# A change to a kernel

A Trainium2 kernel in Tile for eight cores. Each change is traced through the code before it is run; then its result is given, and at the end why.

## The inputs

From the reference program:

~~~python
kernel_name = 'mk_prb_d1_jaxref_r4_f7141c'
~~~

The reference program's inputs, by name, type and shape, before any split over the cores:

~~~text
L0_attn_input_tensor: bfloat16 [8, 512, 256]
L0_attn_ln_gamma: bfloat16 [256]
L0_attn_ln_beta: bfloat16 [256]
L0_attn_W_in: bfloat16 [256, 1160]
L0_attn_b_in: bfloat16 [1160]
L0_attn_A_log: bfloat16 [8]
L0_attn_D_skip: bfloat16 [8]
L0_attn_dt_bias: bfloat16 [8]
L0_attn_W_out: bfloat16 [512, 256]
L0_attn_b_out: bfloat16 [256]
L0_ffn_Wq: bfloat16 [256, 256]
L0_ffn_bq: bfloat16 [256]
L0_ffn_Wk: bfloat16 [256, 256]
L0_ffn_bk: bfloat16 [256]
L0_ffn_Wv: bfloat16 [256, 256]
L0_ffn_bv: bfloat16 [256]
L0_ffn_Wo: bfloat16 [256, 256]
L0_ffn_bo: bfloat16 [256]
L0_ffn_router_w: bfloat16 [256, 1]
L0_ffn_router_b: bfloat16 [1]
L0_ffn_W1: bfloat16 [4, 256, 1024]
L0_ffn_b1: bfloat16 [4, 1024]
L0_ffn_W2: bfloat16 [4, 1024, 256]
L0_ffn_b2: bfloat16 [4, 256]
L0_ffn_ln1_g: bfloat16 [256]
L0_ffn_ln1_b: bfloat16 [256]
L0_ffn_ln2_g: bfloat16 [256]
L0_ffn_ln2_b: bfloat16 [256]
~~~

## The kernel

This version passes the check below.

~~~python
from concourse import bass, mybir
from concourse.bass import MemoryType
from concourse.libnrt import PhysicalAddress, physical_to_logical_core_id
from concourse.replica_groups import get_dma_mask_from_physical
BF = mybir.dt.bfloat16
F32 = mybir.dt.float32
F16 = mybir.dt.float16
I32 = mybir.dt.int32
ACT = mybir.ActivationFunctionType
OP = mybir.AluOpType
AX = mybir.AxisListType
EPS = 1e-5
def input_shard_spec():
    return {"L0_attn_input_tensor": (("core_a", "core_b", "hbm"), None, None)}
def bc(ap, dim, n):
    s = list(ap.shape)
    return ap.unsqueeze(dim).broadcast_to(s[:dim] + [n] + s[dim:])
def to_rank0(arm):
    rank = arm.logical % 8
    chip = arm.pa.phys - arm.pa.phys % 8
    (dst,) = [c for c in range(chip, chip + 8) if physical_to_logical_core_id(c, arm.node_id_4) == arm.logical - rank]
    pa = PhysicalAddress.from_phys(dst, node_id=arm.node_id_4)
    return rank, pa, (0xFFFF if rank == 0 else get_dma_mask_from_physical(arm.pa.phys, dst))
def kernel(tc, ins, outs):
    nc = tc.nc
    V, S, T, G = nc.vector, nc.scalar, nc.tensor, nc.gpsimd
    A = {k[8:]: v for k, v in ins.items() if k.startswith("L0_attn_")}
    F = {k[7:]: v for k, v in ins.items() if k.startswith("L0_ffn_")}
    x_in = A["input_tensor"]
    pid = nc.partition_id(engines=[mybir.EngineType.SP, mybir.EngineType.Pool])
    import contextlib
    es = contextlib.ExitStack()
    with es:
        cst = es.enter_context(tc.tile_pool(name="cst", bufs=1))
        sm = es.enter_context(tc.tile_pool(name="sm", bufs=2))
        hp = es.enter_context(tc.tile_pool(name="hp", bufs=2))
        es_m = contextlib.ExitStack()
        es_a = contextlib.ExitStack()
        pha = es_a.enter_context(tc.tile_pool(name="pha", bufs=1))
        wk = es_a.enter_context(tc.tile_pool(name="wk", bufs=2))
        def ct(shape, dt, name):
            return cst.tile(shape, dt, name=name, tag=name)
        def at(shape, dt, name):
            return pha.tile(shape, dt, name=name, tag=name)
        one_bf = ct([128, 128], BF, "one_bf")
        V.memset(one_bf[:], 1.0)
        ident = ct([128, 128], BF, "ident")
        G.affine_select(out=ident[:], in_=one_bf[:], pattern=[[-1, 128]], compare_op=OP.is_equal, fill=0.0, base=0, channel_multiplier=1)
        hm = ct([128, 8], F32, "hm")
        V.memset(hm[:], 1.0)
        G.affine_select(out=hm[:], in_=hm[:], pattern=[[-16, 8]], compare_op=OP.is_ge, fill=0.0, base=0, channel_multiplier=1)
        G.affine_select(out=hm[:], in_=hm[:], pattern=[[16, 8]], compare_op=OP.is_ge, fill=0.0, base=15, channel_multiplier=-1)
        hmx = ct([128, 2], F32, "hmx")
        nhalf = ct([128, 8], F32, "nhalf")
        V.memset(nhalf[:], -0.5)
        epst = ct([128, 1], F32, "epst")
        V.memset(epst[:], EPS)
        eidx = ct([128, 4, 2], F32, "eidx")
        for e in range(4):
            G.memset(eidx[:, e, :], float(e))
        x_sb = ct([128, 4, 256], BF, "x_sb")
        def load_w(name, src, eng, kd, n):
            t = (at if name in ("win", "wq", "wkk", "wv", "wout") else ct)([128, kd, n], BF, name)
            eng.dma_start(out=t[:], in_=src.rearrange("(k p) n -> p k n", p=128))
            return t
        vr = ct([8, 128], BF, "vr")
        def row(r, src, n):
            nc.sync.dma_start(out=vr[r:r + n, :], in_=src.rearrange("(r c) -> r c", c=128))
        def bcast(name, src, n):
            t = ct([128, n], BF, name)
            nc.sync.dma_start(out=t[:], in_=bc(src, 0, 128))
            return t
        for tb in range(4):
            (nc.sync if tb % 2 == 0 else nc.scalar).dma_start(out=x_sb[:, tb, :], in_=x_in[0, tb * 128:(tb + 1) * 128, :])
        wq = load_w("wq", F["Wq"][:, :], nc.scalar, 2, 256)
        wkk = load_w("wkk", F["Wk"][:, :], nc.scalar, 2, 256)
        row(4, F["bq"][:], 2)
        row(6, F["bk"][:], 2)
        row(0, A["ln_gamma"][:], 2)
        row(2, A["ln_beta"][:], 2)
        win = at([128, 2, 1160], BF, "win")
        nc.sync.dma_start(out=win[:, :, 1024:1160], in_=A["W_in"][:, 1024:1160].rearrange("(k p) n -> p k n", p=128))
        vrb = ct([2, 128], BF, "vrb")
        nc.sync.dma_start(out=vrb[0:1, :], in_=A["b_in"][1024:1152].unsqueeze(0))
        nc.sync.dma_start(out=vrb[1:2, 0:64], in_=A["b_in"][1088:1152].unsqueeze(0))
        nc.sync.dma_start(out=vrb[1:2, 64:128], in_=A["b_in"][1024:1088].unsqueeze(0))
        dtb_b = bcast("dtb_b", A["dt_bias"][:], 8)
        binc_b = bcast("binc_b", A["b_in"][1024:1160], 136)
        alog_b = bcast("alog_b", A["A_log"][:], 8)
        vr2 = ct([32, 128], BF, "vr2")
        bv_b = bcast("bv_b", F["bv"][:], 256)
        wv = load_w("wv", F["Wv"][:, :], nc.sync, 2, 256)
        nc.sync.dma_start(out=win[:, :, 512:1024], in_=A["W_in"][:, 512:1024].rearrange("(k p) n -> p k n", p=128))
        dsk_b = bcast("dsk_b", A["D_skip"][:], 8)
        bin_b = bcast("bin_b", A["b_in"][512:1024], 512)
        brow = ct([128, 1024], BF, "brow")
        G.memset(brow[:], 0.0)
        nc.sync.dma_start(out=brow[0:1, 0:512], in_=A["b_in"][0:512].unsqueeze(0))
        nc.sync.dma_start(out=win[:, :, 0:512], in_=A["W_in"][:, 0:512].rearrange("(k p) n -> p k n", p=128))
        wo = load_w("wo", F["Wo"][:, :], nc.sync, 2, 256)
        wout = load_w("wout", A["W_out"][:, :], nc.sync, 4, 256)
        nc.sync.dma_start(out=brow[0:1, 512:768], in_=F["bo"][:].unsqueeze(0))
        nc.sync.dma_start(out=brow[0:1, 768:1024], in_=A["b_out"][:].unsqueeze(0))
        nc.sync.dma_start(out=brow[1:2, 768:1024], in_=F["ln2_b"][:].unsqueeze(0))
        g1_b = bcast("g1_b", F["ln1_g"][:], 256)
        b1l_b = bcast("b1l_b", F["ln1_b"][:], 256)
        g2_b = bcast("g2_b", F["ln2_g"][:], 256)
        rw_b = bcast("rw_b", F["router_w"].rearrange("a b -> (a b)"), 256)
        nc.sync.dma_start(out=vr2[:], in_=F["b1"].rearrange("e (r c) -> (e r) c", c=128))
        rb_b = bcast("rb_b", F["router_b"][:], 1)
        b2r = ct([128, 1024], BF, "b2r")
        G.memset(b2r[:], 0.0)
        b2d = ct([8, 2, 256], BF, "b2d")
        G.memset(b2d[:], 0.0)
        for q in range(2):
            nc.sync.dma_start(out=b2d[q * 4:q * 4 + 4, q, :], in_=F["b2"][:, :])
        nc.sync.dma_start(out=b2r[0:1, :], in_=F["b2"].rearrange("e n -> (e n)").unsqueeze(0))
        w1 = ct([128, 4, 2, 1024], BF, "w1")
        w2 = ct([128, 4, 8, 256], BF, "w2")
        for e in range(4):
            nc.sync.dma_start(out=w1[:, e], in_=F["W1"][e].rearrange("(k p) n -> p k n", p=128))
            nc.sync.dma_start(out=w2[:, e], in_=F["W2"][e].rearrange("(k p) n -> p k n", p=128))
        S.preload_act_table_set("natural_log_exp_and_others")
        one_h = ct([128, 128], F16, "one_h")
        G.memset(one_h[:], 1.0)
        row0 = ct([128, 128], BF, "row0")
        G.affine_select(out=row0[:], in_=one_bf[:], pattern=[[0, 128]], compare_op=OP.is_ge, fill=0.0, base=0, channel_multiplier=-1)
        row1 = ct([128, 128], BF, "row1")
        G.affine_select(out=row1[:], in_=one_bf[:], pattern=[[0, 128]], compare_op=OP.is_ge, fill=0.0, base=1, channel_multiplier=-1)
        tri_bf = ct([128, 128], BF, "tri_bf")
        G.affine_select(out=tri_bf[:], in_=one_bf[:], pattern=[[1, 128]], compare_op=OP.is_ge, fill=0.0, base=0, channel_multiplier=-1)
        tri_h = ct([128, 128], F16, "tri_h")
        G.affine_select(out=tri_h[:], in_=one_h[:], pattern=[[1, 128]], compare_op=OP.is_ge, fill=0.0, base=0, channel_multiplier=-1)
        u_h = ct([128, 128], F16, "u_h")
        G.affine_select(out=u_h[:], in_=one_h[:], pattern=[[-1, 128]], compare_op=OP.is_gt, fill=0.0, base=0, channel_multiplier=1)
        psA = es_a.enter_context(tc.tile_pool(name="psA", bufs=4, space=MemoryType.PSUM))
        psS = es_a.enter_context(tc.tile_pool(name="psS", bufs=2, space=MemoryType.PSUM))
        def pA(dt=F32, n=512):
            return psA.tile([128, n], dt, name="pA", tag="pA")
        def warm(n):
            wm = pA()
            for i in range(n):
                T.matmul(wm[:, 0:128], lhsT=one_bf[:], rhs=one_bf[:], start=True, stop=True)
        warm(44)
        man = {mybir.EngineType.PE, mybir.EngineType.Activation}
        es_m.enter_context(tc.manual_schedule(engines=man | {mybir.EngineType.DVE}))
        xst = ct([128, 4, 6], F32, "xst")
        mv = ct([128, 4, 2], F32, "mv")
        rs = ct([128, 2, 4], F32, "rs")
        ve = ct([128, 2, 4], F32, "ve")
        for i in range(2):
            b = slice(2 * i, 2 * i + 2)
            for tb in (2 * i, 2 * i + 1):
                V.bn_stats(out=xst[:, tb, :], in_=x_sb[:, tb, :])
            for tb in (2 * i, 2 * i + 1):
                V.bn_aggr(out=mv[:, tb, :], in_=xst[:, tb, :])
            V.tensor_scalar(out=ve[:, 0, b], in0=mv[:, b, 1], scalar1=EPS, scalar2=None, op0=OP.add)
            V.scalar_tensor_tensor(out=ve[:, 1, b], in0=ve[:, 0, b], scalar=EPS, in1=mv[:, b, 1], op0=OP.mult, op1=OP.add)
            S.activation(out=ve[:, :, b], in_=ve[:, :, b], func=ACT.Ln)
            S.activation(out=rs[:, :, b], in_=ve[:, :, b], func=ACT.Exp, scale=-0.5)
        xn = ct([128, 4, 256], F32, "xn")
        xnb = at([128, 4, 256], BF, "xnb")
        nmb = at([128, 4, 256], BF, "nmb")
        for i in range(4):
            V.tensor_scalar(out=xnb[:, i, :], in0=x_sb[:, i, :], scalar1=mv[:, i, 0:1], scalar2=rs[:, 0, i:i + 1], op0=OP.subtract, op1=OP.mult)
        def do_nmb(i):
            V.tensor_scalar(out=nmb[:, i, :], in0=x_sb[:, i, :], scalar1=mv[:, i, 0:1], scalar2=rs[:, 1, i:i + 1], op0=OP.subtract, op1=OP.mult)
        V.tensor_reduce(out=hmx[:], in_=hm[:].rearrange("p (i j) -> p j i", j=2), axis=AX.X, op=OP.add)
        do_nmb(0)
        xT = at([128, 2, 512], BF, "xT")
        uT = at([128, 2, 512], BF, "uT")
        pts = [pA(BF, 1024) for _ in range(2)]
        for tb in range(4):
            for kd in range(2):
                T.transpose(pts[kd][:, tb * 128:(tb + 1) * 128], xnb[:, tb, kd * 128:(kd + 1) * 128], ident[:])
        S.copy(out=xT[:, 0, :], in_=pts[0][:, 0:512])
        V.tensor_copy(out=xT[:, 1, :], in_=pts[1][:, 0:512])
        vc = ct([128, 10], F32, "vc")
        pt = pA(BF, 1024)
        T.transpose(pt[:, 0:8], vr[:], ident[0:8, 0:8])
        V.tensor_copy(out=vc[:, 0:8], in_=pt[:, 0:8])
        b1c = ct([128, 32], F32, "b1c")
        def do_b1c():
            pt = pA(BF, 1024)
            T.transpose(pt[:, 0:32], vr2[:], ident[0:32, 0:32])
            V.tensor_copy(out=b1c[:], in_=pt[:, 0:32])
        bq4 = ct([128, 2], F32, "bq4")
        V.tensor_scalar(out=bq4[:], in0=vc[:, 4:6], scalar1=0.25, scalar2=None, op0=OP.mult)
        qT = at([128, 2, 512], BF, "qT")
        kz = at([128, 2, 2, 512], BF, "kz")
        bkm = ct([128, 2, 2], F32, "bkm")
        for j in range(2):
            V.tensor_scalar(out=bkm[:, j, :], in0=vc[:, 6:8], scalar1=hmx[:, j:j + 1], scalar2=None, op0=OP.mult)
        vaug = at([128, 4, 16, 17], BF, "vaug")
        G.memset(vaug[:, :, :, 16:17], 1.0)
        def proj_fm(w, m):
            p = pA()
            for kd in range(2):
                T.matmul(p[:], lhsT=w[:, kd, m * 128:(m + 1) * 128], rhs=xT[:, kd, :], start=(kd == 0), stop=(kd == 1))
            return p
        def do_q(m):
            p = proj_fm(wq, m)
            if m == 0:
                for c in (slice(0, 256), slice(256, 512)):
                    S.activation(out=qT[:, m, c], in_=p[:, c], func=ACT.Identity, bias=bq4[:, m:m + 1], scale=0.25)
            else:
                V.tensor_scalar(out=qT[:, m, :], in0=p[:], scalar1=0.25, scalar2=bq4[:, m:m + 1], op0=OP.mult, op1=OP.add)
        def do_k(m):
            p = proj_fm(wkk, m)
            def mask(j, c=slice(0, 512)):
                V.tensor_scalar(out=kz[:, j, m, c], in0=p[:, c], scalar1=hmx[:, j:j + 1], scalar2=bkm[:, j, m:m + 1], op0=OP.mult, op1=OP.add)
            mask(0, slice(0, 256))
            mask(0, slice(256, 512))
            return lambda: mask(1)
        def do_v(kb):
            p = pA()
            for kd in range(2):
                T.matmul(p[:, 0:256], lhsT=xT[:, kd, kb * 128:(kb + 1) * 128], rhs=wv[:, kd, :], start=(kd == 0), stop=(kd == 1))
            src = p[:, 0:256].rearrange("p (h d) -> p h d", d=16)
            V.tensor_tensor(out=vaug[:, kb, :, 0:16], in0=src, in1=bv_b[:].rearrange("p (h d) -> p h d", d=16), op=OP.add)
        def do_uT():
            for kd in range(2):
                pt = pA(BF, 1024)
                for tb in range(4):
                    T.transpose(pt[:, tb * 128:(tb + 1) * 128], nmb[:, tb, kd * 128:(kd + 1) * 128], ident[:])
                V.tensor_scalar(out=uT[:, kd, :], in0=pt[:, 0:512], scalar1=vc[:, kd:kd + 1], scalar2=vc[:, 2 + kd:3 + kd], op0=OP.mult, op1=OP.add)
        for i in range(4):
            G.tensor_scalar(out=xn[:, i, :], in0=x_sb[:, i, :], scalar1=mv[:, i, 0:1], scalar2=rs[:, 0, i:i + 1], op0=OP.subtract, op1=OP.mult)
        btm = at([128, 4, 128], BF, "btm")
        G.memset(btm[:, :, 64:128], 0.0)
        dtp = ct([128, 4, 8], F32, "dtp")
        dbias = ct([128, 8], F32, "dbias")
        dI = at([128, 8, 128], BF, "dI")
        G.tensor_tensor(out=dI[:], in0=bc(ident[:], 1, 8), in1=bc(dsk_b[:], 2, 128), op=OP.mult)
        aneg = ct([128, 8], F32, "aneg")
        dab = ct([128, 32], F32, "dab")
        dtv = ct([128, 4, 8], F32, "dtv")
        dtf = dtp[:].rearrange("p a b -> p (a b)")
        dta = ct([128, 4, 8], F16, "dta")
        dtt = ct([128, 4, 8], F32, "dtt")
        dec = ct([128, 3, 4, 8], F32, "dec")
        def do_dt():
            S.activation(out=aneg[:], in_=alog_b[:], func=ACT.Exp)
            ps = []
            for tb in range(4):
                p = pA()
                for kd in range(2):
                    T.matmul(p[:, 0:136], lhsT=uT[:, kd, tb * 128:(tb + 1) * 128], rhs=win[:, kd, 1024:1160], start=(kd == 0), stop=(kd == 1))
                ps.append(p)
            for tb in range(4):
                V.tensor_tensor(out=dtp[:, tb, :], in0=ps[tb][:, 128:136], in1=dbias[:], op=OP.add)
            for tb in range(4):
                V.tensor_tensor(out=btm[:, tb, 0:64], in0=ps[tb][:, 0:64], in1=binc_b[:, 0:64], op=OP.add)
            V.scalar_tensor_tensor(out=dab[:], in0=dtf, scalar=-1.0, in1=dtf, op0=OP.mult, op1=OP.min)
            S.activation(out=dab[:], in_=dab[:], func=ACT.Exp)
            S.activation(out=dab[:], in_=dab[:], func=ACT.Ln, bias=1.0)
        def do_dt2():
            V.scalar_tensor_tensor(out=dtv[:].rearrange("p a b -> p (a b)"), in0=dtf, scalar=0.0, in1=dab[:], op0=OP.max, op1=OP.add)
            V.tensor_tensor(out=dtt[:], in0=dtv[:], in1=bc(aneg[:], 1, 4), op=OP.mult)
            V.tensor_scalar(out=dta[:], in0=dtt[:], scalar1=-1.0, scalar2=-60000.0, op0=OP.mult, op1=OP.max)
        def do_dec():
            pd = pA()
            dflat = dta[:].rearrange("p a b -> p (a b)")
            T.matmul(pd[:, 0:32], lhsT=tri_h[:], rhs=dflat, start=True, stop=True)
            T.matmul(pd[:, 32:64], lhsT=u_h[:], rhs=dflat, start=True, stop=True)
            T.matmul(pd[:, 64:96], lhsT=one_h[:], rhs=dflat, start=True, stop=True)
            S.preload_act_table_set("exp_and_others")
            S.activation(out=dec[:].rearrange("p a b c -> p (a b c)"), in_=pd[:, 0:96], func=ACT.Exp)
        attn = ct([128, 4, 256], BF, "attn")
        aT = ct([128, 2, 512], BF, "aT")
        x1 = ct([128, 4, 256], F32, "x1")
        x1T = ct([128, 2, 512], BF, "x1T")
        keys = ct([128, 4], F32, "keys")
        msk = ct([128, 4, 4], F32, "msk")
        l1 = ct([128, 4, 2], F32, "l1")
        rs1 = ct([128, 4], F32, "rs1")
        def ln1_t(half, ps):
            pt = ps(BF, 1024)
            for kd in range(2):
                for q in range(2):
                    c = (kd * 2 + q) * 128
                    T.transpose(pt[:, c:c + 128], attn[:, half * 2 + q, kd * 128:(kd + 1) * 128], ident[:])
            V.tensor_copy(out=aT[:, :, half * 256:(half + 1) * 256], in_=pt[:, 0:512].rearrange("p (k t) -> p k t", k=2))
        def ln1_w(tb, ps):
            p = ps()
            T.matmul(p[:, 0:256], lhsT=row0[:], rhs=brow[:, 512:768], start=True, stop=False)
            for kd in range(2):
                T.matmul(p[:, 0:256], lhsT=aT[:, kd, tb * 128:(tb + 1) * 128], rhs=wo[:, kd, :], start=False, stop=(kd == 1))
            V.tensor_tensor(out=x1[:, tb, :], in0=p[:, 0:256], in1=xn[:, tb, :], op=OP.add)
            st = sm.tile([128, 6], F32, name="st", tag="st")
            V.bn_stats(out=st[:], in_=x1[:, tb, :])
            V.bn_aggr(out=l1[:, tb, :], in_=st[:])
        def rstd(dst, mvs, on_act):
            v2 = sm.tile([128, 1], F32, name="v2", tag="v2")
            if on_act:
                S.activation(out=v2[:], in_=mvs, func=ACT.Ln, bias=epst[:, 0:1])
                S.activation(out=dst, in_=v2[:], func=ACT.Exp, scale=-0.5)
            else:
                V.tensor_scalar(out=v2[:], in0=mvs, scalar1=EPS, scalar2=None, op0=OP.add)
                G.tensor_tensor(out=dst, in0=v2[:], in1=nhalf[:, 0:1], op=OP.pow)
        def ln1_n(tb):
            V.scalar_tensor_tensor(out=x1[:, tb, :], in0=x1[:, tb, :], scalar=l1[:, tb, 0:1], in1=g1_b[:], op0=OP.subtract, op1=OP.mult)
            x1b = sm.tile([128, 256], BF, name="x1b", tag="x1b")
            V.scalar_tensor_tensor(out=x1b[:], in0=x1[:, tb, :], scalar=rs1[:, tb:tb + 1], in1=b1l_b[:], op0=OP.mult, op1=OP.add)
            G.tensor_scalar(out=x1[:, tb, :], in0=x1[:, tb, :], scalar1=rs1[:, tb:tb + 1], scalar2=None, op0=OP.mult)
            G.tensor_tensor(out=x1[:, tb, :], in0=x1[:, tb, :], in1=b1l_b[:], op=OP.add)
            return x1b
        def ln1_x(half, ps, x1bs, on_act):
            pt = ps(BF, 1024)
            for q in range(2):
                for kd in range(2):
                    c = (kd * 2 + q) * 128
                    T.transpose(pt[:, c:c + 128], x1bs[q][:, kd * 128:(kd + 1) * 128], ident[:])
            dst = x1T[:, :, half * 256:(half + 1) * 256]
            src = pt[:, 0:512].rearrange("p (k t) -> p k t", k=2)
            if on_act:
                S.copy(out=dst, in_=src)
            else:
                V.tensor_copy(out=dst, in_=src)
        def router(half):
            for tb in (half * 2, half * 2 + 1):
                kj = sm.tile([128, 256], F32, name="kj", tag="kj")
                V.scalar_tensor_tensor(out=kj[:], in0=x1[:, tb, :], scalar=1.0, in1=rw_b[:], op0=OP.mult, op1=OP.mult, accum_out=keys[:, tb:tb + 1])
            hs = slice(half * 2, half * 2 + 2)
            kk = sm.tile([128, 2], F32, name="kk", tag="kk")
            V.tensor_scalar(out=kk[:], in0=keys[:, hs], scalar1=rb_b[:, 0:1], scalar2=None, op0=OP.add)
            ki = sm.tile([128, 2], I32, name="ki", tag="ki")
            kf = sm.tile([128, 2], F32, name="kf", tag="kf")
            gt = sm.tile([128, 2], F32, name="gt", tag="gt")
            V.tensor_copy(out=ki[:], in_=kk[:])
            V.tensor_copy(out=kf[:], in_=ki[:])
            V.tensor_tensor(out=gt[:], in0=kf[:], in1=kk[:], op=OP.is_gt)
            V.tensor_tensor(out=ki[:], in0=kf[:], in1=gt[:], op=OP.subtract)
            V.tensor_scalar(out=ki[:], in0=ki[:], scalar1=3, scalar2=None, op0=OP.bitwise_and)
            V.tensor_copy(out=kf[:], in_=ki[:])
            V.tensor_tensor(out=msk[:, :, hs], in0=bc(kf[:], 1, 4), in1=eidx[:], op=OP.is_equal)
            mb = sm.tile([128, 2, 4], BF, name="mb", tag="mb")
            V.tensor_tensor(out=mb[:], in0=bc(kf[:], 2, 4), in1=eidx[:].rearrange("p e q -> p q e"), op=OP.is_equal)
            return mb
        def b2_t(mb, ps):
            pt = ps(BF, 1024)
            T.transpose(pt[0:8, 0:128], mb[:].rearrange("p q e -> p (q e)"), ident[:])
            mT = sm.tile([8, 128], BF, name="mT", tag="mT")
            V.tensor_copy(out=mT[:], in_=pt[0:8, 0:128])
            return mT
        def b2_x(half, mT, ps):
            p = ps()
            T.matmul(p[:], lhsT=mT[:], rhs=b2d[:].rearrange("p q n -> p (q n)"), start=True, stop=True)
            xv = x1[:, half * 2:half * 2 + 2, :].rearrange("p q n -> p (q n)")
            V.tensor_tensor(out=xv, in0=p[:], in1=xv, op=OP.add)
        act_q = []
        def flush(n=99):
            for _ in range(min(n, len(act_q))):
                act_q.pop(0)()
        wcb = at([128, 2, 128], BF, "wcb")
        G.tensor_copy(out=wcb[:, :, 0:64], in_=win[:, :, 1088:1152])
        G.tensor_copy(out=wcb[:, :, 64:128], in_=win[:, :, 1024:1088])
        bT = at([128, 512], BF, "bT")
        cT = at([128, 512], BF, "cT")
        G.memset(bT[64:128, :], 0.0)
        def do_vcb():
            pt = pA(BF, 1024)
            T.transpose(pt[:, 0:2], vrb[:], ident[0:2, 0:2])
            V.tensor_copy(out=vc[:, 8:10], in_=pt[:, 0:2])
        def do_bc():
            p = pA()
            for kd in range(2):
                T.matmul(p[:], lhsT=win[:, kd, 1024:1152], rhs=uT[:, kd, :], start=(kd == 0), stop=(kd == 1))
            V.tensor_scalar(out=bT[0:64, :], in0=p[0:64, :], scalar1=vc[0:64, 8:9], scalar2=None, op0=OP.add)
            p = pA()
            for kd in range(2):
                T.matmul(p[:], lhsT=wcb[:, kd, :], rhs=uT[:, kd, :], start=(kd == 0), stop=(kd == 1))
            V.tensor_scalar(out=cT[:], in0=p[:], scalar1=vc[:, 9:10], scalar2=None, op0=OP.add)
        xs = at([128, 4, 512], BF, "xs")
        sz = at([128, 4, 512], BF, "sz")
        dtx = at([128, 4, 512], BF, "dtx")
        dtxe = at([128, 4, 512], BF, "dtxe")
        ded = ct([128, 4, 8], F32, "ded")
        def hv(ap):
            return ap.rearrange("p (h d) -> p h d", d=64)
        def do_xs(tb):
            if tb == 0:
                V.tensor_tensor(out=ded[:], in0=dec[:, 1], in1=dtv[:], op=OP.mult)
            p = pA()
            for kd in range(2):
                T.matmul(p[:], lhsT=uT[:, kd, tb * 128:(tb + 1) * 128], rhs=win[:, kd, 512:1024], start=(kd == 0), stop=(kd == 1))
            V.tensor_tensor(out=xs[:, tb, :], in0=p[:], in1=bin_b[:], op=OP.add)
            G.tensor_tensor(out=hv(dtx[:, tb, :]), in0=hv(xs[:, tb, :]), in1=bc(dtv[:, tb, :], 2, 64), op=OP.mult)
            G.tensor_tensor(out=hv(dtxe[:, tb, :]), in0=hv(xs[:, tb, :]), in1=bc(ded[:, tb, :], 2, 64), op=OP.mult)
        def do_z(tb):
            p = pA()
            T.matmul(p[:], lhsT=row0[:], rhs=brow[:, 0:512], start=True, stop=False)
            for kd in range(2):
                T.matmul(p[:], lhsT=uT[:, kd, tb * 128:(tb + 1) * 128], rhs=win[:, kd, 0:512], start=False, stop=(kd == 1))
            def post():
                th = wk.tile([128, 512], BF, name="th", tag="th")
                S.activation(out=th[:], in_=p[:], func=ACT.Tanh, scale=0.5)
                V.scalar_tensor_tensor(out=sz[:, tb, :], in0=th[:], scalar=1.0, in1=p[:], op0=OP.add, op1=OP.mult)
            act_q.append(post)
        yT = at([128, 4, 512], BF, "yT")
        ss = {"bf": None, "f": None}
        drs = {}
        def do_dr(c):
            drs[c] = wk.tile([128, 8, 128], F16, name="dr", tag="dr")
            G.tensor_tensor(out=drs[c][:], in0=bc(tri_h[:], 1, 8), in1=bc(dta[:, c, :], 2, 128), op=OP.mult)
        gms = {}
        Ls = {}
        Ms = {}
        ys = {}
        def do_gm(c):
            cs = slice(c * 128, (c + 1) * 128)
            pg = pA()
            T.matmul(pg[:, 0:128], lhsT=bT[:, cs], rhs=cT[:, cs], start=True, stop=True)
            gms[c] = wk.tile([128, 128], BF, name="gm", tag="gm")
            V.tensor_tensor(out=gms[c][:], in0=pg[:, 0:128], in1=tri_bf[:], op=OP.mult)
        def do_L(c, hh):
            if hh == 0:
                Ls[c] = wk.tile([128, 8, 128], BF, name="L", tag="L")
                Ms[c] = wk.tile([128, 8, 128], BF, name="M", tag="M")
            L, M = Ls[c], Ms[c]
            pl = pA()
            T.matmul(pl[:], lhsT=u_h[:], rhs=drs[c][:, hh * 4:hh * 4 + 4, :].rearrange("p a b -> p (a b)"), start=True, stop=True)
            def post():
                S.activation(out=L[:, hh * 4:hh * 4 + 4, :].rearrange("p a b -> p (a b)"), in_=pl[:], func=ACT.Exp)
                V.tensor_tensor(out=M[:, hh * 4:hh * 4 + 4, :], in0=L[:, hh * 4:hh * 4 + 4, :], in1=bc(gms[c][:], 1, 4), op=OP.mult)
            act_q.append(post)
        yis = {}
        def do_yi(c):
            pi = pA()
            T.matmul(pi[:], lhsT=cT[:, c * 128:(c + 1) * 128], rhs=ss["bf"][:], start=True, stop=True)
            yis[c] = wk.tile([128, 512], BF, name="yi", tag="yi")
            V.tensor_tensor(out=hv(yis[c][:]), in0=hv(pi[:]), in1=bc(dec[:, 0, c, :], 2, 64), op=OP.mult)
        def do_y(c):
            py = pA()
            for h in range(8):
                hs = slice(h * 64, (h + 1) * 64)
                T.matmul(py[:, hs], lhsT=Ms[c][:, h, :], rhs=dtx[:, c, hs], start=True, stop=False)
                T.matmul(py[:, hs], lhsT=dI[:, h, :], rhs=xs[:, c, hs], start=False, stop=True)
            y = ys[c] = wk.tile([128, 512], BF, name="y", tag="y")
            if c == 0:
                V.tensor_tensor(out=y[:], in0=py[:], in1=sz[:, c, :], op=OP.mult)
            else:
                V.tensor_tensor(out=y[:], in0=py[:], in1=yis[c][:], op=OP.add)
                G.tensor_tensor(out=y[:], in0=y[:], in1=sz[:, c, :], op=OP.mult)
        def do_yT(c):
            pt = pA(BF, 1024)
            for j in range(4):
                T.transpose(pt[:, j * 128:(j + 1) * 128], ys[c][:, j * 128:(j + 1) * 128], ident[:])
            dst = yT[:, :, c * 128:(c + 1) * 128]
            src = pt[:, 0:512].rearrange("p (j t) -> p j t", j=4)
            if c < 2:
                V.tensor_scalar(out=dst, in0=src, scalar1=0.5, scalar2=None, op0=OP.mult)
            else:
                act_q.append(lambda: S.mul(out=dst, in_=src, mul=0.5))
        def do_state(c):
            ps = pA()
            T.matmul(ps[:], lhsT=btm[:, c, :], rhs=dtxe[:, c, :], start=True, stop=True)
            nf = wk.tile([128, 512], F32, name="st_f", tag="st_f")
            nb = wk.tile([128, 512], BF, name="st_bf", tag="st_bf")
            if ss["f"] is None:
                V.tensor_copy(out=nf[:], in_=ps[:])
            else:
                tmp = wk.tile([128, 512], F32, name="sttmp", tag="sttmp")
                G.tensor_tensor(out=hv(tmp[:]), in0=hv(ss["f"][:]), in1=bc(dec[:, 2, c, :], 2, 64), op=OP.mult)
                V.tensor_tensor(out=nf[:], in0=tmp[:], in1=ps[:], op=OP.add)
            G.tensor_copy(out=nb[:], in_=nf[:])
            ss["f"], ss["bf"] = nf, nb
        base = ct([128, 4, 256], F32, "base")
        xx = at([128, 4, 256], F32, "xx")
        def do_xx(i):
            G.tensor_tensor(out=xx[:, i, :], in0=x_sb[:, i, :], in1=xn[:, i, :], op=OP.add)
        def do_base(tb):
            p = pA()
            T.matmul(p[:, 0:256], lhsT=row1[:], rhs=brow[:, 768:1024], start=True, stop=False)
            for j in range(4):
                T.matmul(p[:, 0:256], lhsT=yT[:, j, tb * 128:(tb + 1) * 128], rhs=wout[:, j, :], start=False, stop=(j == 3))
            do_xx(tb)
            if tb == 0:
                V.tensor_tensor(out=base[:, tb, :], in0=p[:, 0:256], in1=xx[:, tb, :], op=OP.add)
                return
            def post():
                S.copy(out=base[:, tb, :], in_=p[:, 0:256])
                G.tensor_tensor(out=base[:, tb, :], in0=base[:, tb, :], in1=xx[:, tb, :], op=OP.add)
            act_q.append(post)
        o_sb = ct([128, 4, 2, 4, 2], F32, "o_rz")
        ptp = es_a.enter_context(tc.tile_pool(name="ptp", bufs=6))
        lim = ct([128, 2, 2], F32, "lim")
        bad = ct([128, 2], F32, "bad")
        badb = ct([128, 2], BF, "badb")
        bint = ct([1, 1], I32, "bint")
        def check_z(half):
            z = o_sb[:, half * 2:half * 2 + 2].rearrange("p a b c d -> p (a b c d)")
            V.tensor_reduce(out=lim[:, half, 0:1], in_=z, axis=AX.X, op=OP.max)
            V.tensor_reduce(out=lim[:, half, 1:2], in_=z, axis=AX.X, op=OP.min)
            V.tensor_scalar(out=bad[:, half:half + 1], in0=lim[:, half, 1:2], scalar1=1e-30, scalar2=None, op0=OP.is_lt)
            V.scalar_tensor_tensor(out=badb[:, half:half + 1], in0=lim[:, half, 0:1], scalar=1e20, in1=bad[:, half:half + 1], op0=OP.is_gt, op1=OP.add)
        def flag():
            pz = pA()
            for half in range(2):
                T.matmul(pz[0:1, 0:1], lhsT=one_bf[:, 0:1], rhs=badb[:, half:half + 1], start=(half == 0), stop=(half == 1))
            V.tensor_copy(out=bint[:], in_=pz[0:1, 0:1])
        def do_scores(half, m, j, kp):
            sc = [psS.tile([128, 2, 2, 256], F32, name="sc", tag="sc") for _ in range(2)]
            for k2 in range(2):
                kb = kp * 2 + k2
                for i in range(4):
                    r = slice(32 * i, 32 * i + 32)
                    T.matmul(sc[i // 2][:, i % 2, k2, :], lhsT=kz[r, j, m, kb * 128:(kb + 1) * 128], rhs=qT[r, m, half * 256:(half + 1) * 256], start=True, stop=True)
            pts = []
            for a in range(2):
                pt = ptp.tile([128, 2, 2, 256], BF, name="pt", tag="pt")
                S.activation(out=pt[:], in_=sc[a][:], func=ACT.Exp)
                pts.append(pt)
                if a == 0:
                    flush(1)
            flush()
            return pts
        def do_pv(half, m, j, pts):
            op = pA()
            o = op[:, 0:136].rearrange("p (q i c) -> p q i c", q=2, i=4)
            for i in range(4):
                for q in range(2):
                    for kb in range(4):
                        T.matmul(o[:, q, i, :], lhsT=pts[kb // 2][i // 2][:, i % 2, kb % 2, q * 128:(q + 1) * 128], rhs=vaug[:, kb, m * 8 + 2 * i + j, :], start=(kb == 0), stop=(kb == 3))
            qs = slice(half * 2, half * 2 + 2)
            rz = o_sb[:, qs, m, :, j]
            V.reciprocal(out=rz, in_=o[:, :, :, 16])
            V.tensor_tensor(out=attn[:, qs, m * 128:(m + 1) * 128].rearrange("p q (i j d) -> p q i j d", j=2, d=16)[:, :, :, j, :], in0=o[:, :, :, 0:16], in1=bc(rz, 3, 16), op=OP.mult)
            if m == 1 and j == 1 and half == 0:
                check_z(half)
        def relu(out, p, col, on_act):
            if on_act:
                S.activation(out=out, in_=p, func=ACT.Relu, bias=col)
            else:
                V.tensor_scalar(out=out, in0=p, scalar1=col, scalar2=0.0, op0=OP.add, op1=OP.max)
        def ffn0(e):
            box = {}
            def up(f2, late=False):
                if f2 == 0:
                    box["h"] = hp.tile([128, 8, 256], BF, name="hT", tag="hT")
                hT = box["h"]
                p = pA()
                for i in range(2):
                    f = f2 * 2 + i
                    for kd in range(2):
                        T.matmul(p[:, i * 256:(i + 1) * 256], lhsT=w1[:, e, kd, f * 128:(f + 1) * 128], rhs=x1T[:, kd, 0:256], start=(kd == 0), stop=(kd == 1))
                for i in range(2):
                    f = f2 * 2 + i
                    r = (hT[:, f, :], p[:, i * 256:(i + 1) * 256], b1c[:, e * 8 + f:e * 8 + f + 1])
                    relu(*r, late == "act")
            def down(q):
                hT = box["h"]
                p = pA()
                for f in range(8):
                    T.matmul(p[:, 0:256], lhsT=hT[:, f, q * 128:(q + 1) * 128], rhs=w2[:, e, f, :], start=(f == 0), stop=(f == 7))
                V.scalar_tensor_tensor(out=x1[:, q, :], in0=p[:, 0:256], scalar=msk[:, e, q:q + 1], in1=x1[:, q, :], op0=OP.mult, op1=OP.add)
            return [lambda late=False: up(0, late), lambda late=False: up(1, late), lambda late=False: up(2, late), lambda late=False: up(3, late), lambda: down(0), lambda: down(1)]
        def ln1(half, ps, on_act):
            box = {}
            def n(tb):
                box[tb] = ln1_n(tb)
            a, b = half * 2, half * 2 + 1
            w = [lambda tb=tb: (ln1_w(tb, ps), rstd(rs1[:, tb:tb + 1], l1[:, tb, 1:2], on_act)) for tb in (a, b)]
            return {
                "t": lambda: ln1_t(half, ps),
                "w": lambda: (w[0](), w[1]()),
                "n": lambda: (n(a), n(b)),
                "x": lambda: ln1_x(half, ps, (box[a], box[b]), on_act),
                "r": lambda: box.update(m=router(half)),
                "bt": lambda: box.update(m=b2_t(box["m"], ps)),
                "bx": lambda: b2_x(half, box["m"], ps),
            }
        def pF(dt=F32, n=1024):
            return psS.tile([128, 2 * n if dt == BF else 1024], dt, name="sc", tag="sc")
        def safe_softmax():
            rv = nc.values_load(bint[0:1, 0:1], min_val=0, max_val=256)
            kh = at([128, 2, 512], BF, "kh")
            qs = at([128, 2, 128], BF, "qs")
            vs = at([128, 4, 17], BF, "vs")
            mk2 = at([128, 2, 16], F32, "mk2")
            pf = at([128, 1024], BF, "pf")
            nm = at([128, 1], F32, "nm")
            rz = at([128, 1], F32, "rz")
            a_s = at([128, 256], BF, "a_s")
            aTs = at([128, 2, 128], BF, "aTs")
            x1s = at([128, 256], F32, "x1s")
            sts = at([128, 6], F32, "sts")
            l1s = at([128, 4], F32, "l1s")
            w1s = at([128, 2, 128], BF, "w1s")
            w2s = at([128, 256], BF, "w2s")
            hx = at([128, 256], BF, "hx")
            zz = at([128, 256], BF, "zz")
            with tc.If(rv > 0, preferred_fallthrough_block=False):
                G.memset(mk2[:], 0.0)
                G.memset(zz[:], 0.0)
                for m in range(2):
                    G.tensor_copy(out=mk2[:, m, m * 8:m * 8 + 8], in_=hm[:])
                with tc.For_i(0, 16, 1) as hd:
                    G.tensor_tensor(out=kh[:], in0=kz[:, 0], in1=kz[:, 1], op=OP.add)
                    for m in range(2):
                        G.tensor_scalar(out=kh[:, m, :], in0=kh[:, m, :], scalar1=mk2[:, m, bass.ds(hd, 1)], scalar2=None, op0=OP.mult)
                    G.tensor_copy(out=vs[:], in_=vaug[:, :, bass.ds(hd, 1), :].rearrange("p k a c -> p k (a c)"))
                    with tc.For_i(0, 4, 1) as qb:
                        G.tensor_copy(out=qs[:], in_=qT[:, :, bass.ds(qb * 128, 128)])
                        sc = pF()
                        for m in range(2):
                            T.matmul(sc[:, 0:512], lhsT=qs[:, m, :], rhs=kh[:, m, :], start=(m == 0), stop=(m == 1))
                        V.tensor_reduce(out=nm[:], in_=sc[:, 0:512], axis=AX.X, op=OP.max, negate=True)
                        S.activation(out=pf[:, 0:512], in_=sc[:, 0:512], func=ACT.Exp, bias=nm[:, 0:1])
                        tp = pF(BF)
                        for kb in range(4):
                            T.transpose(tp[:, kb * 128:(kb + 1) * 128], pf[:, kb * 128:(kb + 1) * 128], ident[:])
                        V.tensor_copy(out=pf[:, 512:1024], in_=tp[:, 0:512])
                        o = pF()
                        for kb in range(4):
                            T.matmul(o[:, 0:17], lhsT=pf[:, 512 + kb * 128:512 + (kb + 1) * 128], rhs=vs[:, kb, :], start=(kb == 0), stop=(kb == 3))
                        V.reciprocal(out=rz[:], in_=o[:, 16:17])
                        V.tensor_scalar(out=attn[:].rearrange("p q d -> p (q d)")[:, bass.ds(qb * 256 + hd * 16, 16)], in0=o[:, 0:16], scalar1=rz[:, 0:1], scalar2=None, op0=OP.mult)
                with tc.For_i(0, 4, 1) as tb:
                    G.tensor_copy(out=a_s[:], in_=attn[:, bass.ds(tb, 1), :].rearrange("p a d -> p (a d)"))
                    tp = pF(BF)
                    for kd in range(2):
                        T.transpose(tp[:, kd * 128:(kd + 1) * 128], a_s[:, kd * 128:(kd + 1) * 128], ident[:])
                    V.tensor_copy(out=aTs[:].rearrange("p k t -> p (k t)"), in_=tp[:, 0:256])
                    p = pF()
                    T.matmul(p[:, 0:256], lhsT=row0[:], rhs=brow[:, 512:768], start=True, stop=False)
                    for kd in range(2):
                        T.matmul(p[:, 0:256], lhsT=aTs[:, kd, :], rhs=wo[:, kd, :], start=False, stop=(kd == 1))
                    V.tensor_tensor(out=x1s[:], in0=p[:, 0:256], in1=xn[:, bass.ds(tb, 1), :].rearrange("p a d -> p (a d)"), op=OP.add)
                    V.bn_stats(out=sts[:], in_=x1s[:])
                    V.bn_aggr(out=l1s[:, 0:2], in_=sts[:])
                    V.tensor_scalar(out=l1s[:, 2:3], in0=l1s[:, 1:2], scalar1=EPS, scalar2=None, op0=OP.add)
                    G.tensor_tensor(out=l1s[:, 3:4], in0=l1s[:, 2:3], in1=nhalf[:, 0:1], op=OP.pow)
                    V.scalar_tensor_tensor(out=x1s[:], in0=x1s[:], scalar=l1s[:, 0:1], in1=g1_b[:], op0=OP.subtract, op1=OP.mult)
                    V.scalar_tensor_tensor(out=x1s[:], in0=x1s[:], scalar=l1s[:, 3:4], in1=b1l_b[:], op0=OP.mult, op1=OP.add)
                    G.tensor_copy(out=a_s[:], in_=x1s[:])
                    G.tensor_copy(out=x1[:, bass.ds(tb, 1), :].rearrange("p a d -> p (a d)"), in_=x1s[:])
                    tp = pF(BF)
                    for kd in range(2):
                        T.transpose(tp[:, kd * 128:(kd + 1) * 128], a_s[:, kd * 128:(kd + 1) * 128], ident[:])
                    V.tensor_copy(out=x1T[:, :, bass.ds(tb * 128, 128)], in_=tp[:, 0:256].rearrange("p (k t) -> p k t", k=2))
                router(0)
                with tc.For_i(0, 4, 1) as e:
                    acc = pF()
                    for q in range(2):
                        T.matmul(acc[:, q * 512:q * 512 + 256], lhsT=row0[:], rhs=b2r[:, bass.ds(e * 256, 256)], start=True, stop=False)
                    with tc.For_i(0, 8, 1) as f:
                        G.tensor_copy(out=w1s[:], in_=w1[:, bass.ds(e, 1), :, bass.ds(f * 128, 128)].rearrange("p a k n -> p (a k) n"))
                        G.tensor_copy(out=w2s[:], in_=w2[:].rearrange("p e f n -> p (e f n)")[:, bass.ds(e * 2048 + f * 256, 256)])
                        p = pF()
                        for kd in range(2):
                            T.matmul(p[:, 0:256], lhsT=w1s[:, kd, :], rhs=x1T[:, kd, 0:256], start=(kd == 0), stop=(kd == 1))
                        V.tensor_scalar(out=hx[:], in0=p[:, 0:256], scalar1=b1c[:, bass.ds(e * 8 + f, 1)], scalar2=0.0, op0=OP.add, op1=OP.max)
                        for q in range(2):
                            T.matmul(acc[:, q * 512:q * 512 + 256], lhsT=hx[:, q * 128:(q + 1) * 128], rhs=w2s[:], start=False, stop=False)
                    for q in range(2):
                        T.matmul(acc[:, q * 512:q * 512 + 256], lhsT=row0[:], rhs=zz[:], start=False, stop=True)
                        V.scalar_tensor_tensor(out=x1[:, q, :], in0=acc[:, q * 512:q * 512 + 256], scalar=msk[:].rearrange("p e t -> p (e t)")[:, bass.ds(e * 4 + q, 1)], in1=x1[:, q, :], op0=OP.mult, op1=OP.add)
        ff = [ffn0(e) for e in range(4)]
        def P(fn, *a):
            return lambda: fn(*a)
        def L2(c):
            return lambda: (do_L(c, 0), do_L(c, 1), do_dr(c + 1) if c < 3 else None)
        def xg(c):
            return lambda: (do_xs(c), do_gm(c))
        la = ln1(0, pA, False)
        plan = [
            [P(warm, 8), do_dt],
            [do_dt2, P(do_v, 0), P(do_v, 1), P(do_v, 2), P(do_v, 3), do_vcb, do_bc, do_dec, P(do_dr, 0), P(do_xs, 0)],
            [lambda: do_k(1)(), P(do_q, 1), P(do_gm, 0)],
            [L2(0), P(do_z, 0)],
            [xg(1)],
            [P(do_state, 0), P(do_y, 0), P(do_z, 1)],
            [L2(1), P(do_yT, 0)],
            [xg(2), P(do_yi, 1), P(do_base, 0)],
            [P(do_state, 1), P(do_y, 1), P(do_z, 2), la["t"]],
            [la["w"], L2(2), P(do_yT, 1)],
            [la["n"], xg(3), P(do_yi, 2), P(do_base, 1)],
            [P(do_state, 2), P(do_y, 2), L2(3), P(do_z, 3), do_b1c, la["x"]],
            [ff[0][0], ff[0][1], P(do_yT, 2), P(do_yi, 3)],
            [ff[0][2], ff[0][3], P(do_y, 3), la["r"], P(do_base, 2)],
            [ff[0][4], ff[1][0], P(do_yT, 3), la["bt"], ff[1][1]],
            [ff[0][5], P(do_base, 3), la["bx"], ff[1][2]],
        ]
        k1 = do_k(0)
        do_q(0)
        for i in range(1, 4):
            do_nmb(i)
        do_uT()
        V.tensor_tensor(out=dbias[:], in0=binc_b[:, 128:136], in1=dtb_b[:], op=OP.add)
        k1()
        es_m.close()
        es_m.enter_context(tc.manual_schedule(engines=man))
        steps = [(half, m, j, kp) for half in range(2) for m in range(2) for j in range(2) for kp in range(2)]
        prev = None
        cur = []
        for s, (half, m, j, kp) in enumerate(steps):
            flush(1)
            cur.append(do_scores(half, m, j, kp))
            if prev is not None:
                do_pv(*prev)
                prev = None
            if kp == 1:
                prev = (half, m, j, cur)
                cur = []
            for f in plan[s]:
                f()
        flush()
        S.preload_act_table_set("natural_log_exp_and_others")
        do_pv(*prev)
        lb = ln1(1, pA, True)
        def late(f, how="dve"):
            return lambda: f(how)
        for f in [late(ff[1][3], "act"), lb["t"], late(ff[2][0], "act"), lb["w"], P(check_z, 1), ff[1][4], lb["n"], late(ff[2][1], "act"), ff[1][5], flag, late(ff[2][2]), late(ff[2][3], "act"), late(ff[3][0]), lb["x"],
                  ff[2][4], late(ff[3][1], "act"), late(ff[3][2]), late(ff[3][3], "act"), ff[2][5], ff[3][4], ff[3][5]]:
            f()
        es_m.close()
        safe_softmax()
        es_a.close()
        psW = es.enter_context(tc.tile_pool(name="psW", bufs=3, space=MemoryType.PSUM))
        psB = es.enter_context(tc.tile_pool(name="psB", bufs=4, space=MemoryType.PSUM))
        def pB(dt=F32, n=512):
            return psB.tile([128, n], dt, name="pB", tag="pB")
        mine = ct([128, 4, 256], BF, "mine")
        l2 = ct([128, 4, 2], F32, "l2")
        rs2 = ct([128, 4], F32, "rs2")
        def ffn1(n, tb, e):
            ts = slice(tb * 128, tb * 128 + 128)
            box = []
            def up():
                hT = hp.tile([128, 8, 256], BF, name="hT", tag="hT")
                box.append(hT)
                for f4 in range(2):
                    p = pB()
                    for i in range(4):
                        f = f4 * 4 + i
                        for kd in range(2):
                            T.matmul(p[:, i * 128:(i + 1) * 128], lhsT=w1[:, e, kd, f * 128:(f + 1) * 128], rhs=x1T[:, kd, ts], start=(kd == 0), stop=(kd == 1))
                    for i in range(4):
                        f = f4 * 4 + i
                        relu(hT[:, f, 0:128], p[:, i * 128:(i + 1) * 128], b1c[:, e * 8 + f:e * 8 + f + 1], f4 == 0 or n in (0, 1, 6))
            def down_last():
                hT = box[0]
                st = sm.tile([128, 2, 6], F32, name="st2", tag="st2")
                for c in range(2):
                    cs = slice(c * 128, (c + 1) * 128)
                    p = pB()
                    for f in range(8):
                        T.matmul(p[:, 0:128], lhsT=hT[:, f, 0:128], rhs=w2[:, e, f, cs], start=(f == 0), stop=(f == 7))
                    V.scalar_tensor_tensor(out=x1[:, tb, cs], in0=p[:, 0:128], scalar=msk[:, e, tb:tb + 1], in1=x1[:, tb, cs], op0=OP.mult, op1=OP.add)
                    V.bn_stats(out=st[:, c, :], in_=x1[:, tb, cs])
                return st
            def down():
                hT = box[0]
                if n == 7:
                    return down_last()
                p = psW.tile([128, 256], F32, name="pW", tag="pW")
                for f in range(8):
                    T.matmul(p[:], lhsT=hT[:, f, 0:128], rhs=w2[:, e, f, :], start=(f == 0), stop=(f == 7))
                V.scalar_tensor_tensor(out=x1[:, tb, :], in0=p[:], scalar=msk[:, e, tb:tb + 1], in1=x1[:, tb, :], op0=OP.mult, op1=OP.add)
            return up, down
        every = ct([128, 4, 8, 256], BF, "every")
        cc = es.enter_context(tc.collective(replica_groups=[list(range(8))], shared_outs=[every[:]], sems=4))
        def ln2(tb, st=None):
            if st is None:
                st = sm.tile([128, 6], F32, name="st", tag="st")
                V.bn_stats(out=st[:], in_=x1[:, tb, :])
            V.bn_aggr(out=l2[:, tb, :], in_=st[:])
            rstd(rs2[:, tb:tb + 1], l2[:, tb, 1:2], True)
            V.scalar_tensor_tensor(out=x1[:, tb, :], in0=x1[:, tb, :], scalar=l2[:, tb, 0:1], in1=g2_b[:], op0=OP.subtract, op1=OP.mult)
            V.scalar_tensor_tensor(out=mine[:, tb, :], in0=x1[:, tb, :], scalar=rs2[:, tb:tb + 1], in1=base[:, tb, :], op0=OP.mult, op1=OP.add)
            for arm in tc.SwitchCoreId([mybir.EngineType.Pool]):
                rank, pa, mask = to_rank0(arm)
                cc.remote_dma(every[:, tb, rank, :], mine[:, tb, :], remote_sem=cc.sems[tb], pid=pa.pnc, routing_id=pa.rid, dma_engine_mask=mask)
            with tc.If(pid == 0):
                cc.wait_inc(cc.sems[tb], 96, acquire=[every[:, tb]])
                nc.sync.dma_start(out=outs[0][:, tb * 128:(tb + 1) * 128, :].rearrange("r p d -> p r d"), in_=every[:, tb])
        mb = router(1)
        units = [(tb, *ffn1(tb * 4 + e - 8, tb, e)) for tb in (2, 3) for e in range(4)]
        units[0][1]()
        for n, (tb, up, down) in enumerate(units):
            if n == 6:
                es_m.enter_context(tc.manual_schedule(engines=man | {mybir.EngineType.DVE}))
            if n + 1 < len(units):
                units[n + 1][1]()
            if n == 2:
                mT = b2_t(mb, pB)
            st = down()
            if n == 2:
                b2_x(1, mT, pB)
            if n in (1, 2):
                ln2(n - 1)
            if n == 3:
                ln2(2)
        es_m.close()
        ln2(3, st)
~~~

## The check

Each version is built for the chip and then run in the instruction-level simulator with its race detector on. The run must end, and the outputs must be finite and agree with the reference within bounds. A version can fail by a data race, a semaphore race, a deadlock, NaN or inf, wrong values, a read of memory that it has not written, or a refusal by the build. The simulator fills memory that was never written with NaN and refuses most reads of bytes that still belong to an earlier tile. Tile gives a tile its slot at its first write; tiles of one tag take their slots in the order in which the code first writes them, while other ready work may be reordered; a deadlock over slots is found when the kernel is built. The race detector takes semaphore waits and drains, with what follows from them, as order. Queue order serves between TensorE's matmuls and transposes, except in the row-tile case below; on another engine it does not order a compute instruction's write after an earlier compute instruction's read, whatever the distance. It also counts as data races, when nothing orders them, two engines on one PSUM bank and 32-partition quadrant, reads included; two matmuls from different row tiles of one tiling mode into one bank and quadrant; and two Pool instructions in which different Q7 cores both read or both write the same 16 partitions, the cores being counted from each operand's start partition. A wait on an engine's compute instruction covers its earlier compute instructions. Most reads of SBUF or PSUM bytes last written under another tensor's name are refused, padding included.

## Change 1, to the kernel above

~~~diff
--- before.py
+++ after.py
@@ -66,14 +66,16 @@
         vr = ct([8, 128], BF, "vr")
         def row(r, src, n):
             nc.sync.dma_start(out=vr[r:r + n, :], in_=src.rearrange("(r c) -> r c", c=128))
-        def bcast(name, src, n):
+        def bcast(name, src, n, eng=nc.sync):
             t = ct([128, n], BF, name)
-            nc.sync.dma_start(out=t[:], in_=bc(src, 0, 128))
+            eng.dma_start(out=t[:], in_=bc(src, 0, 128))
             return t
         for tb in range(4):
             (nc.sync if tb % 2 == 0 else nc.scalar).dma_start(out=x_sb[:, tb, :], in_=x_in[0, tb * 128:(tb + 1) * 128, :])
         wq = load_w("wq", F["Wq"][:, :], nc.scalar, 2, 256)
         wkk = load_w("wkk", F["Wk"][:, :], nc.scalar, 2, 256)
+        dtb_b = bcast("dtb_b", A["dt_bias"][:], 8, nc.scalar)
+        binc_b = bcast("binc_b", A["b_in"][1024:1160], 136, nc.scalar)
         row(4, F["bq"][:], 2)
         row(6, F["bk"][:], 2)
         row(0, A["ln_gamma"][:], 2)
@@ -84,8 +86,6 @@
         nc.sync.dma_start(out=vrb[0:1, :], in_=A["b_in"][1024:1152].unsqueeze(0))
         nc.sync.dma_start(out=vrb[1:2, 0:64], in_=A["b_in"][1088:1152].unsqueeze(0))
         nc.sync.dma_start(out=vrb[1:2, 64:128], in_=A["b_in"][1024:1088].unsqueeze(0))
-        dtb_b = bcast("dtb_b", A["dt_bias"][:], 8)
-        binc_b = bcast("binc_b", A["b_in"][1024:1160], 136)
         alog_b = bcast("alog_b", A["A_log"][:], 8)
         vr2 = ct([32, 128], BF, "vr2")
         bv_b = bcast("bv_b", F["bv"][:], 256)
@@ -240,18 +240,21 @@
         dtt = ct([128, 4, 8], F32, "dtt")
         dec = ct([128, 3, 4, 8], F32, "dec")
         def do_dt():
+            V.tensor_tensor(out=dbias[:], in0=binc_b[:, 128:136], in1=dtb_b[:], op=OP.add)
             S.activation(out=aneg[:], in_=alog_b[:], func=ACT.Exp)
             ps = []
-            for tb in range(4):
+            for t2 in range(2):
                 p = pA()
-                for kd in range(2):
-                    T.matmul(p[:, 0:136], lhsT=uT[:, kd, tb * 128:(tb + 1) * 128], rhs=win[:, kd, 1024:1160], start=(kd == 0), stop=(kd == 1))
-                ps.append(p)
-            for tb in range(4):
-                V.tensor_tensor(out=dtp[:, tb, :], in0=ps[tb][:, 128:136], in1=dbias[:], op=OP.add)
-            for tb in range(4):
-                V.tensor_tensor(out=btm[:, tb, 0:64], in0=ps[tb][:, 0:64], in1=binc_b[:, 0:64], op=OP.add)
+                for i in range(2):
+                    tb = t2 * 2 + i
+                    for kd in range(2):
+                        T.matmul(p[:, i * 136:(i + 1) * 136], lhsT=uT[:, kd, tb * 128:(tb + 1) * 128], rhs=win[:, kd, 1024:1160], start=(kd == 0), stop=(kd == 1))
+                ps.append(p[:, 0:272].rearrange("p (t n) -> p t n", t=2))
+            for t2 in range(2):
+                V.tensor_tensor(out=dtp[:, t2 * 2:t2 * 2 + 2, :], in0=ps[t2][:, :, 128:136], in1=bc(dbias[:], 1, 2), op=OP.add)
             V.scalar_tensor_tensor(out=dab[:], in0=dtf, scalar=-1.0, in1=dtf, op0=OP.mult, op1=OP.min)
+            for t2 in range(2):
+                V.tensor_tensor(out=btm[:, t2 * 2:t2 * 2 + 2, 0:64], in0=ps[t2][:, :, 0:64], in1=bc(binc_b[:, 0:64], 1, 2), op=OP.add)
             S.activation(out=dab[:], in_=dab[:], func=ACT.Exp)
             S.activation(out=dab[:], in_=dab[:], func=ACT.Ln, bias=1.0)
         def do_dt2():
@@ -686,15 +689,14 @@
         do_q(0)
         for i in range(1, 4):
             do_nmb(i)
-        do_uT()
-        V.tensor_tensor(out=dbias[:], in0=binc_b[:, 128:136], in1=dtb_b[:], op=OP.add)
-        k1()
-        es_m.close()
-        es_m.enter_context(tc.manual_schedule(engines=man))
+        plan[0] = [do_uT, P(warm, 8), do_dt, k1]
         steps = [(half, m, j, kp) for half in range(2) for m in range(2) for j in range(2) for kp in range(2)]
         prev = None
         cur = []
         for s, (half, m, j, kp) in enumerate(steps):
+            if s == 1:
+                es_m.close()
+                es_m.enter_context(tc.manual_schedule(engines=man))
             flush(1)
             cur.append(do_scores(half, m, j, kp))
             if prev is not None:
~~~

### Trace

1. The diff in order.
 - `bcast` gains `eng=nc.sync`, and the DMA is issued by `eng`.
 - The loads of `dtb_b` and `binc_b` move up and go to `nc.scalar`. The two old lines on `nc.sync` go.
 - `do_dt` now writes `dbias` first. Four `pA` tiles become two, each holding two token blocks at columns 0:136 and 136:272. The `dtp` and `btm` adds go from four each to two each, and `dab`'s min moves ahead of the `btm` adds.
 - `do_uT`, `dbias`, `k1` and the change of manual schedule leave the place before the loop. `plan[0]` becomes `[do_uT, P(warm, 8), do_dt, k1]`, and the schedule change moves to the top of trip `s == 1`.

2. The loads. `t = ct([128, n], BF, name)` still makes one tile under its own tag, and one DMA fills it whole: `dtb_b` [128, 8] and `binc_b` [128, 136]. Source and tile are both in bf16 form as before, so no cast is asked of the ACT queue, and the Trainium skill on DMA allows plain copies from SP and ACT. The default `nc.sync` exists when `bcast` is defined. Does any reader come before the write? Readers are `dbias` and the `btm` adds in `do_dt`, traced later, so Tile places a wait on the DMA. That closes it.

3. Shapes in `do_dt`. Trip t2=0: i=0 gives tb=0 and columns 0:136; i=1 gives tb=1 and columns 136:272. Trip t2=1: tb=2 and tb=3. Each matmul takes `win[:, kd, 1024:1160]`, which is 136 columns. The last column is 272, or 1088 bytes, inside one 2048-byte bank. The view `p (t n) -> p t n` with t=2 is [128, 2, 136]. The slice `128:136` gives [128, 2, 8] against `dtp[:, t2*2:t2*2+2, :]`, also [128, 2, 8], and `bc(dbias[:], 1, 2)` is [128, 2, 8]. For `btm` all three are [128, 2, 64]. Column meaning is unchanged: 0:64 is B and 128:136 is dt. Each add has one PSUM input and one SBUF input, which is legal on VectorE.

4. Does the second group's start harm the first? In one bank the order on PE is tb=0 kd 0, kd 1, then tb=1 kd 0 with start. By the Trainium skill on PSUM, a starting matmul clears bits over the bank and quadrants but not data. The first group has already had its kd=1 matmul, and nothing accumulates into columns 0:136 afterwards. The group of tb=1 starts and adds within its own columns. The sums are right.

5. Can VectorE read a bank while PE writes its other half? The `dtp` add for t2=0 reads `[:, :, 128:136]`, spanning both groups, so its dependency includes tb=1's kd=1 matmul, the last on that tile. The PE then writes the t2=1 tile in another bank. The `btm` reads follow on VectorE. Slot reuse by a later `pA` tile waits for the release, which depends on all accessors. No collision.

6. The slots of `pA`, four in all, with VectorE, PE and ACT in program order during trip 0. `do_k(0)` takes one tile, call it K, whose last reader is now `mask(1)` inside `k1`, after `do_dt`. `do_q(0)` takes Q; `do_uT` takes U0 and U1; warm takes W; `do_dt` takes D0 and D1. After K, Q, U0, U1 all four are taken, as in the old code. W needs a release. Could it have to wait for K? K's reader on VectorE stands behind the `btm` adds, which need D1, which PE writes after W; strict rotation would close a cycle there. But Tile's slots come from a free pool, so W may take any freed slot. Q is read by two ACT activations placed before the scores' exps, and they need only `bq4` and Q. So W takes Q's slot or U0's. D0 and D1 take two of the others. The peak while K is held is K, D0, D1 and W: four.

7. Cross-engine order in trip 0. PE: scores for s=0 (16-column-group work of `kz[r, 0, 0, ...]` and `qT[r, 0, 0:256]`), transposes of `nmb`, warm, `do_dt` matmuls. VectorE: `mask(0)` twice, `do_nmb(1..3)`, two uT evacuations, `dbias`, two `dtp` adds, the min, two `btm` adds, `mask(1)`. ACT: Q's two activations, the exps of the two `sc` tiles, `aneg`, `dab` Exp, `dab` Ln. Scores need mask(0) and Q's activations, both earlier. The uT evacuations need transposes that follow the scores; the first two `sc` tiles fill the two psS slots, so the scores wait for no exp. `dab` Exp needs the VectorE min, which needs the `do_dt` matmuls. Every edge points to something earlier in these lists, so no cycle appears.

8. Trip 1 and beyond. At s=1 the schedule closes and reopens without VectorE; the close and reopen pattern of `es_m` is the one that was before the loop. Scores of s=1 are (0, 0, 0, 1): they read `kz` j=0 only, and their slots wait for s=0's exps, which are ahead on ACT. At s=2, j=1 reads `kz[:, 1, 0]`, which `mask(1)` wrote in trip 0. Was that written in time? `k1` is traced in trip 0, before s=2's reads, so the read waits for it. `safe_softmax` reads both j halves later still.

9. Order on VectorE of `dab` and `btm`. The min reads `dtf`, which views the whole of `dtp`, after both `dtp` adds. The `btm` adds touch columns 0:64; the Pool memset covers 64:128, so the bytes are disjoint. `do_state` reads `btm` later. `dbias` is written once, immediately before its readers, and Tile adds the same-engine wait. `aneg` and `dab` keep their readers in `do_dt2`, trip 1.

10. `do_uT` inside `plan[0]`: `vc` columns 0:4 were written before the loop, `nmb` 0 before and 1 to 3 just before the loop. `uT` readers `do_bc`, `do_xs`, `do_z` come at trip 1 or later. `plan[0]` is replaced after `plan` and `k1` both exist. Nothing is read unwritten.

11. Weighing. The riskiest new access is the long-held K tile across four further `pA` allocations under in-order VectorE; it is closed by allocation from the free pool, since Q, U0 and U1 release without K. The shared bank in `do_dt` is closed by its groups running one after the other. No space grows. The forecast is a pass, with a slot deadlock the remaining doubt.

Verdict before the run: it passes the check (chance of passing: 86 in 100).

### Result

The version passed the check.

## Why change 1 passed

A near version deadlocked:

~~~text
concourse.bass_interp.DeadlockException: Deadlock detected!
Tile pA_434 (needed by I-435, InstMatmult from kernel.py::249) is waiting for a slot of tag 'pA' (without tag= or offset=, a tile's tag is its name) of pool 'psA' (bufs=4); all of that tag's slots are held by pA_375, pA_425, pA_428, pA_431.
If the tiles on a line above must be live at the same time, raise bufs= for their tag or give some of them another tag.
Core 0, ins I-436, InstMatmult from kernel.py::249 deadlocked waiting for instruction I-435, InstMatmult from kernel.py::249 to start in instruction I-436
[cut]
~~~

From that version to this one:

~~~diff
--- before.py
+++ after.py
@@ -244,14 +244,16 @@
             S.activation(out=aneg[:], in_=alog_b[:], func=ACT.Exp)
             ps = []
-            for tb in range(4):
+            for t2 in range(2):
                 p = pA()
-                for kd in range(2):
-                    T.matmul(p[:, 0:136], lhsT=uT[:, kd, tb * 128:(tb + 1) * 128], rhs=win[:, kd, 1024:1160], start=(kd == 0), stop=(kd == 1))
-                ps.append(p)
-            for tb in range(4):
-                V.tensor_tensor(out=dtp[:, tb, :], in0=ps[tb][:, 128:136], in1=dbias[:], op=OP.add)
+                for i in range(2):
+                    tb = t2 * 2 + i
+                    for kd in range(2):
+                        T.matmul(p[:, i * 136:(i + 1) * 136], lhsT=uT[:, kd, tb * 128:(tb + 1) * 128], rhs=win[:, kd, 1024:1160], start=(kd == 0), stop=(kd == 1))
+                ps.append(p[:, 0:272].rearrange("p (t n) -> p t n", t=2))
+            for t2 in range(2):
+                V.tensor_tensor(out=dtp[:, t2 * 2:t2 * 2 + 2, :], in0=ps[t2][:, :, 128:136], in1=bc(dbias[:], 1, 2), op=OP.add)
             V.scalar_tensor_tensor(out=dab[:], in0=dtf, scalar=-1.0, in1=dtf, op0=OP.mult, op1=OP.min)
-            for tb in range(4):
-                V.tensor_tensor(out=btm[:, tb, 0:64], in0=ps[tb][:, 0:64], in1=binc_b[:, 0:64], op=OP.add)
+            for t2 in range(2):
+                V.tensor_tensor(out=btm[:, t2 * 2:t2 * 2 + 2, 0:64], in0=ps[t2][:, :, 0:64], in1=bc(binc_b[:, 0:64], 1, 2), op=OP.add)
             S.activation(out=dab[:], in_=dab[:], func=ACT.Exp)
             S.activation(out=dab[:], in_=dab[:], func=ACT.Ln, bias=1.0)
~~~

The risk lies in the four `pA` slots during trip 0. `do_k(0)` takes one, and its last reader, `mask(1)` in `k1`, now stands behind `do_dt` in `plan[0] = [do_uT, P(warm, 8), do_dt, k1]`. With VectorE under the manual schedule until `s == 1`, that slot cannot come free before every VectorE add in `do_dt` has run.

Three slots remain. The tiles of `do_q(0)`, `do_uT` and `warm` can be released without `k1`, so `do_dt` can have up to three tiles of its own. `for t2 in range(2):` with `p[:, i * 136:(i + 1) * 136]` needs two; 272 fp32 columns, 1088 bytes, fit one 2 KiB bank. Each tile's two groups run one after the other on PE, so the second start spoils no sum.

The near version made one tile per token block. Its message says `pA_434` waits while `pA_375`, `pA_425`, `pA_428` and `pA_431` hold all slots. `kernel.py::249` is the matmul of `do_dt`, and counting tiles and instructions back from `pA_434` through the code gives the first three tiles of `do_dt` at 425, 428 and 431 and the tile of `do_k(0)` at 375. All three stay live until their `btm` adds, which follow the fourth `dtp` add, which needs `pA_434`; `k1` is behind those. The rule, tags' slots bounded by `bufs=4`, comes from the message.

On a chip. No chip run of this version is shown, and a pass in the simulator leaves that open.

The trace in hindsight. Step 6 decided it: with the tile of `do_k(0)` held, "The peak while K is held is K, D0, D1 and W: four" fits `bufs=4`. It rested on allocation from a free pool, which the message bears out: `pA_375` is held while later tiles took the other three slots. The pass settles the slot doubt and the in-order lists of step 7.

Step 7 is false at "16-column-group work of": the scores' operand is `kz[r, j, m, kb * 128:(kb + 1) * 128]` with `r = slice(32 * i, 32 * i + 32)`, so four 32-row slices, i from 0 to 3. Nothing turned on it. Step 11 miscounts at "four further `pA` allocations": six tiles are taken while K is held (Q, U0, U1, W, D0 and D1), the last three of them newly so; step 6 has them all, so the argument stands. The trace did not state that the earlier four-tile form could not fit under the new order.

To carry over. When a tile's last reader is moved behind a block on an engine in fixed order, count that tile as held through the whole block and check that the block's simultaneously live tiles of the same tag fit the remaining slots.
